# A change to a kernel

A Trainium2 kernel in raw Bass. Each change is traced through the code before it is run; then its result is given, and at the end why.

## The inputs

From the reference program:

~~~python
kernel_name = 'mk_decoder_preln_d2_seqx_r8_535db0'
~~~

The reference program's inputs, by name, type and shape:

~~~text
x: float32 [8, 128, 256]
ctx_2048: float32 [8, 128, 256]
L0_attn_W_down_kv: float32 [64, 256]
L0_attn_b_down_kv: float32 [64]
L0_attn_W_up_k: float32 [128, 64]
L0_attn_b_up_k: float32 [128]
L0_attn_W_up_v: float32 [128, 64]
L0_attn_b_up_v: float32 [128]
L0_attn_W_down_q: float32 [64, 256]
L0_attn_b_down_q: float32 [64]
L0_attn_W_up_q: float32 [128, 64]
L0_attn_b_up_q: float32 [128]
L0_attn_W_qr: float32 [1024, 64]
L0_attn_b_qr: float32 [1024]
L0_attn_W_kr: float32 [64, 256]
L0_attn_b_kr: float32 [64]
L0_attn_W_fc: float32 [256, 128]
L0_attn_b_fc: float32 [256]
L0_xattn_Wq: float32 [256, 256]
L0_xattn_Wk: float32 [256, 256]
L0_xattn_Wv: float32 [256, 256]
L0_ffn_factors: float32 [8, 256, 256]
L0_ffn_bias: float32 [256]
L1_attn_w_i: float32 [256, 256]
L1_attn_w_f: float32 [256, 256]
L1_attn_w_g: float32 [256, 256]
L1_attn_w_o: float32 [256, 256]
L1_attn_s_i: float32 [256]
L1_attn_s_f: float32 [256]
L1_attn_s_g: float32 [256]
L1_attn_s_o: float32 [256]
L1_attn_g_norm_w: float32 [256]
L1_xattn_Wq: float32 [256, 256]
L1_xattn_bq: float32 [256]
L1_xattn_Wkv: float32 [256, 512]
L1_xattn_bkv: float32 [512]
L1_xattn_Wp: float32 [256, 256]
L1_xattn_bp: float32 [256]
L1_ffn_w_router: float32 [64, 256]
L1_ffn_w_gate: float32 [64, 256, 192]
L1_ffn_w_up: float32 [64, 256, 192]
L1_ffn_w_down: float32 [64, 192, 256]
L1_ffn_w_sh_gate: float32 [256, 192]
L1_ffn_w_sh_up: float32 [256, 192]
L1_ffn_w_sh_down: float32 [192, 256]
~~~

## The kernel

This version passes the check below. Parts that the changes do not touch are left out, as marked.

~~~python
from contextlib import ExitStack
import concourse.bass as bass
from concourse import mybir
F32 = mybir.dt.float32
BF16 = mybir.dt.bfloat16
U16 = mybir.dt.uint16
U32 = mybir.dt.uint32
ALU = mybir.AluOpType
ACT = mybir.ActivationFunctionType
AX = mybir.AxisListType
P = 128
NT = 8
D = 256
KT = D // P
TOK = NT * P
BANK = 512
MAGIC = 12582912.0
LN255 = 5.541263545158426
AH, ROPE, AC = 16, 64, 8
A_SCALE = 1.0 / (16 + 64) ** 0.5
BH, BD = 32, 8
EH, ED = 16, 16
NE, TOPK, CAP, HID = 64, 4, 32, 192
NG = NE // 4
PAIR = 2 * 2 * 2 * HID + 3 * D
W_COLS = {}
# ... lines 27 to 32 left out
W_ALL = _at
B_COLS = {}
# ... lines 35 to 39 left out
B_ALL = _at
R_COLS = {}
# ... lines 42 to 45 left out
R_ALL = _at
C_COLS = {}
# ... lines 48 to 52 left out
C_ALL = _at
def program(nc, x, ctx_in, w256, w64, wup, wfc, bcol, brow, cst, factors, experts, shdown, out):
    with ExitStack() as ctx:
        def sb(name, shape, dt=F32):
            return ctx.enter_context(nc.sbuf_tensor(name, shape, dt))
        sems = {}
        def S(name):
            if name not in sems:
                sems[name] = ctx.enter_context(nc.semaphore(name))
            return sems[name]
# ... lines 63 to 66 left out
        W = sb("W", [P, KT, W_ALL])
# ... lines 68 to 76 left out
        ARENA = 32 * 1024
        ar = sb("ar", [P, ARENA])
        place = [0]
        def take(cols, dt=F32, shape=None, **kw):
            n = cols if dt == F32 else (cols + 1) // 2
            v = ar[:, place[0]:place[0] + n]
            place[0] += n
            assert place[0] <= ARENA, place[0]
            if dt != F32:
                v = v.bitcast(dt)
            return v.rearrange(shape, **kw) if shape else v
        ps = ctx.enter_context(nc.psum_tensor("ps", [P, 8 * BANK], F32))
        def bank(i, n=1):
            return ps[:, i * BANK:(i + n) * BANK]
        def w(name, kt, a=0, b=None):
            at, n = W_COLS[name]
            return W[:, kt, at + a:at + (n if b is None else b)]
        def bcol_(name, i=0):
            return bc[:, B_COLS[name][0] + i:B_COLS[name][0] + i + 1]
        def row(name):
            at, n = R_COLS[name]
            return br[:, at:at + n]
        def const(name):
            at, n = C_COLS[name]
            return cs[:, at:at + n]
        ident = const("id")
        def tok(t, n=1):
            return slice(t * P, (t + n) * P)
# ... lines 105 to 129 left out
        b_ss = take(2 * NT * BH, shape="p (s n) -> p s n", s=2)
        b_qT = take(KT * TOK, shape="p (k n) -> p k n", k=KT)
        b_kT = take(KT * TOK, shape="p (k n) -> p k n", k=KT)
        b_kM = take(KT * 4 * TOK, shape="p (k j n) -> p k j n", k=KT, j=4)
        b_v = take(NT * BH * 32, shape="p (t h d) -> p t h d", t=NT, h=BH)
        b_oT = take(2 * 512, shape="p (b n) -> p b n", b=2)
# ... lines 136 to 139 left out
        place[0] = 0
        d_f = take(KT * TOK, shape="p (k n) -> p k n", k=KT)
        d_n = take(KT * TOK, shape="p (k n) -> p k n", k=KT)
        d_i = take(KT * TOK, shape="p (k n) -> p k n", k=KT)
        d_g = take(KT * TOK, shape="p (k n) -> p k n", k=KT)
        d_u = take(KT * TOK, shape="p (k n) -> p k n", k=KT)
        d_h = take(KT * TOK, shape="p (k n) -> p k n", k=KT)
        d_sc = take(8)
        d_r = take(3 * NT, shape="p (s n) -> p s n", s=3)
        d_y = take(2 * D, shape="p (s n) -> p s n", s=2)
        place[0] = 0
        e_k4T = take(8 * TOK, BF16, "p (i n) -> p i n", i=8)
        e_q4T = take(2 * 8 * TOK, BF16, "p (s i n) -> p s i n", s=2, i=8)
        e_v = take(NT * D, BF16, "p (t d) -> p t d", t=NT)
        e_u = take(3 * 1024, U16, "p (b n) -> p b n", b=3)
# ... lines 155 to 161 left out
        e_sum = take(NT * EH)
        e_rd = take(EH)
        e_wp = take(KT * D, shape="p (k n) -> p k n", k=KT)
        e_oT = take(2 * KT * P, shape="p (b k n) -> p b k n", b=2, k=KT)
        e_end = place[0]
        e_kf = take(NT * D)
        e_r = take(NT * D)
        e_k4 = take(NT * 1024, BF16, "p (t h r d) -> p t h r d", t=NT, h=EH, r=4)
        e_vi = take(KT * TOK, BF16, "p (k n) -> p k n", k=KT)
        e_vf = take(KT * TOK, shape="p (k n) -> p k n", k=KT)
        e_qf = take(2 * D, shape="p (b d) -> p b d", b=2)
        place[0] = 0
        xg = take(2 * (D + NE), shape="p (b d) -> p b d", b=2)
        xgT = take(2 * D, shape="p (b k n) -> p b k n", b=2, k=KT)
        sg = take(2 * HID, shape="p (b d) -> p b d", b=2)
        hg = take(2 * D, shape="p (b d) -> p b d", b=2)
        hgT = take(2 * D, shape="p (b k n) -> p b k n", b=2, k=2)
        yg = take(2 * D, shape="p (b d) -> p b d", b=2)
        f_to = take(2 * TOK, shape="p (b n) -> p b n", b=2)
        f_num = take(TOK)
        f_wG = take(NT * NE, shape="p (t e) -> p t e", t=NT)
        f_mask = take(NT * 64, BF16, "p (t e) -> p t e", t=NT)
        f_Rb = take(NT * 64, BF16, "p (t e) -> p t e", t=NT)
        f_utb = take(P, BF16)
        f_oneb = take(P, BF16)
        f_pw = take(8, shape="p (b n) -> p b n", b=2)
        f_last = place[0]
        f_oh = take(NT * 4 * 64, shape="p (t k e) -> p t k e", t=NT, k=4)
        f_cmp = take(NT * 2048, BF16, "p (t g e c) -> p t g e c", t=NT, g=NG, c=CAP)
        f_rc = take(2048, BF16, "p (g e c) -> p g e c", g=NG, c=CAP)
        f_end = place[0]
        SLOTS = (ARENA - f_last) // PAIR // 2 * 2
        slots = [ar[:, ARENA - (i + 1) * PAIR:ARENA - i * PAIR] for i in range(SLOTS)]
        EARLY = (ARENA - e_end) // PAIR
        MID = (ARENA - max(e_end, f_end)) // PAIR if f_end > e_end else (ARENA - f_end) // PAIR
        assert EARLY <= MID < SLOTS
        lg = sb("lg", [P, NT, NE])
        mx = sb("mx", [P, NT, 8])
        ix = sb("ix", [P, NT, 8], U32)
        ixf = sb("ixf", [P, NT, 8])
        wsm = sb("wsm", [P, 2, NT])
        pw = sb("pw", [P, NG])
        tokr = sb("tokr", [P, NG])
        tokf = sb("tokf", [P, NG])
        toki = sb("toki", [P, NG], U32)
        shd = sb("shd", [P, 2, D])
        h_dram = nc.dram_tensor("h_dram", (TOK, D + NE), F32, kind="Internal").ap()
        LNS = 6
        ROUND = 3
        block = ctx.enter_context(nc.Block())
        def head_of(g, j):
            return 2 * j + g % 2 + 8 * (g // 2)
        def on_scalar(n):
            return n % 2 == 1
        def e_turned(eng, n):
            eng.wait_ge(S("E_uTP"), n + 1)
            if n >= 3:
                eng.wait_ge(S("E_oP"), n - 2)
            o, i = e_uT[:, n % 3, :, :].rearrange("p k n -> p (k n)"), bank(6).bitcast(U16)
            if on_scalar(n):
                eng.activation(o, i, ACT.Copy).then_inc(S("E_uT"), 1)
            else:
                eng.tensor_copy(o, i).then_inc(S("E_uT"), 1)
        @block.sync
        def _(sp):
            sp.dma_start(xs[:], x.rearrange("t p d -> p t d")).then_inc(S("x_in"), 16)
            sp.dma_start(ctxr, ctx_in.rearrange("t p d -> p t d")).then_inc(S("ctx_in"), 16)
            sp.dma_start(cs[:], cst).then_inc(S("cst_in"), 16)
            sp.dma_start(bc[:], bcol).then_inc(S("bc_in"), 16)
            n = W_COLS["bq"][0]
            sp.dma_start(W[:, :, 0:n], w256[:, :, 0:n]).then_inc(S("wA_in"), 16)
            sp.dma_start(br[:], brow.partition_broadcast(P)).then_inc(S("br_in"), 16)
            sp.wait_ge(S("ctxT"), 4)
            sp.dma_start(w64s, w64).then_inc(S("wA2_in"), 16)
            sp.dma_start(wups, wup).then_inc(S("wA2_in"), 16)
            sp.dma_start(wfcs, wfc).then_inc(S("wA2_in"), 16)
            sp.dma_start(W[:, :, n:W_ALL], w256[:, :, n:W_ALL]).then_inc(S("wB_in"), 16)
            sp.dma_start(shd[:], shdown).then_inc(S("shd_in"), 16)
            sp.wait_ge(S("A_x"), NT)
            sp.dma_start(fac, factors).then_inc(S("fac_in"), 16)
            sp.wait_ge(S("E_k4T"), 8)
            sp.wait_ge(S("E_q4T"), NT)
            sp.wait_ge(S("E_v"), 2)
            for i in range(EARLY):
                sp.dma_start(slots[i], experts[i]).then_inc(S(f"slot{i // 2}"), 16)
            sp.wait_ge(S("ln_row"), NT * LNS)
            h_rows = h_dram.rearrange("(t p) d -> p t d", p=P)
            sp.dma_start(h_rows[:, :, 0:D], hrow[:]).then_inc(S("h_out"), 16)
            for i in range(EARLY, MID):
                sp.dma_start(slots[i], experts[i]).then_inc(S(f"slot{i // 2}"), 16)
            sp.wait_ge(S("F_wG"), 1)
            sp.dma_start(h_rows[:, :, D:D + NE], f_wG).then_inc(S("h_out"), 16)
            sp.wait_ge(S("F_tokP"), 1)
            for i in range(MID, SLOTS):
                sp.dma_start(slots[i], experts[i]).then_inc(S(f"slot{i // 2}"), 16)
            for g in range(NG):
                for i in range(SLOTS + 2 * g, min(SLOTS + 2 * g + 2, NE // 2)):
                    if i % 2 == 0:
                        sp.wait_ge(S("F_yP"), g + 1)
                    sp.dma_start(slots[i % SLOTS], experts[i]).then_inc(S(f"slot{i % SLOTS // 2}"), 16)
            for t in range(NT):
                sp.wait_ge(S("F_x"), t // 2 + 1)
                sp.dma_start(out[t], xs[:, t, :]).then_inc(S("out"), 16)
            sp.wait_ge(S("out"), 16 * NT)
        @block.gpsimd
        def _(pool):
            pool.memset(eps[:, 0:1], 1e-5).then_inc(S("eps"), 1)
            pool.memset(eps[:, 1:2], 1e-6).then_inc(S("eps"), 1)
            pool.wait_ge(S("ctxT"), 4)
            pool.memset(a_v, 0.0).then_inc(S("A_v0"), 1)
            pool.wait_ge(S("A_v0"), 1)
            pool.memset(a_v[:, :, :, AC:AC + 1], 1.0).then_inc(S("A_v0"), 1)
            pool.wait_ge(S("A_kc"), 2)
            pool.wait_ge(S("cst_in"), 16)
            for j in range(4):
                pool.tensor_scalar(a_kc[:, j, :], a_kcr, const("mask")[:, j:j + 1], None,
                                   ALU.mult).then_inc(S("A_kM"), 1)
            for n in range(16):
                c, j = n // 8, n % 8
                pool.wait_ge(S("A_t"), 2 * (n + 1))
                if c == 1:
                    pool.wait_ge(S("A_S"), 2 * 4)
                b = (n % 2) * 2
                pool.tensor_tensor(a_q[:, j, :], a_t1[:, b, :], a_t1[:, b + 1, :], ALU.add).then_inc(S("A_q"), 1)
            pool.wait_ge(S("br_in"), 16)
            for t in range(NT):
                pool.tensor_tensor(xs[:, t, :], xs[:, t, :], row("fc"), ALU.add).then_inc(S("A_xb"), 1)
            pool.wait_ge(S("A_x"), NT)
            pool.memset(b_v, 0.0).then_inc(S("B_v0"), 1)
            pool.wait_ge(S("B_v0"), 1)
            pool.memset(b_v[:, :, :, BD:BD + 1], 1.0).then_inc(S("B_v0"), 1)
            pool.wait_ge(S("B_kT"), 4)
            for k in range(KT):
                for j in range(4):
                    pool.tensor_scalar(b_kM[:, k, j, :], b_kT[:, k, :], const("mask")[:, j:j + 1], None,
                                       ALU.mult).then_inc(S("B_kM"), 1)
            pool.wait_ge(S("fac_in"), 16)
            for r in range(1, 8):
                if r > 1:
                    pool.wait_ge(S("C_fac"), r - 1)
                pool.tensor_tensor(fac[:, 0, :], fac[:, 0, :], fac[:, r, :], ALU.add).then_inc(S("C_fac"), 1)
            pool.wait_ge(S("D_x"), NT)
            pool.memset(e_k4[:, :, :, 3, :], 0.0).then_inc(S("E_0"), 1)
            pool.wait_ge(S("E_0"), 1)
            for s in range(2):
                if s:
                    pool.wait_ge(S("E_0"), 2)
                r = slice(64 * (1 - s), 64 * (1 - s) + 64)
                pool.memset(e_q4T[r, s, :, :], 0.0).then_inc(S("E_0"), 1)
            pool.wait_ge(S("E_x"), NT)
            pool.iota(f_rc, [[0, NG], [0, 4], [1, CAP]], base=0, channel_multiplier=0,
                      allow_small_or_imprecise_dtypes=True).then_inc(S("F_num"), 1)
            pool.wait_ge(S("F_num"), 1)
            pool.iota(f_num, [[1, TOK]], base=0, channel_multiplier=0,
                      allow_small_or_imprecise_dtypes=True).then_inc(S("F_num"), 1)
            pool.wait_ge(S("F_toki"), 1)
            pool.wait_ge(S("h_out"), 32)
            for g in range(NG):
                if g >= 2:
                    pool.wait_ge(S("F_xgP"), g - 1)
                    pool.wait_ge(S("F_pw"), g - 1)
                pool.indirect_dma_start(xg[:, g % 2, :], None, h_dram,
                                        bass.IndirectOffsetOnAxis(ap=toki[:, g:g + 1], axis=0)
                                        ).then_inc(S(f"F_xg{g % 2}"), 16)
        @block.tensor
        def _(pe):
            def mm(o, l, r, start=True, stop=True, **kw):
                return pe.matmul(o, l, r, start=start, stop=stop, **kw)
            def to_columns(src, n, wait):
                for c in range(2):
                    for t in range(4 * c, 4 * c + 4):
                        wait(t)
                        for k in range(KT):
                            i = pe.transpose(bank(2 * c + k)[:, tok(t % 4)], src[:, t, k * P:(k + 1) * P], ident)
                            if t % 4 == 3:
                                i.then_inc(S(n), 1)
            def norm_columns(k):
                def wait(t):
                    pe.wait_ge(S("ln_row"), NT * k + t + 1)
                to_columns(hrow if k != ROUND else hrow, "ln_T", wait)
            pe.wait_ge(S("cst_in"), 16)
            pe.wait_ge(S("ctx_in"), 16)
            to_columns(ctxr, "ctx_P", lambda t: None)
            pe.wait_ge(S("ctxT"), 4)
            norm_columns(0)
            pe.wait_ge(S("wA_in"), 16)
            pe.wait_ge(S("hT"), 4)
            def columns(name, a, b, src, c, o, n=None):
                for k in range(KT):
                    i = mm(o, w(name, k, a, b), src[:, k, 512 * c:512 * c + 512], k == 0, k == KT - 1)
                if n:
                    i.then_inc(S(n), 1)
# ... lines 354 to 373 left out
            def rotated(c):
                for j in range(8):
                    n = 8 * c + j
                    b = 2 * (n % 2)
                    if n >= 2:
                        pe.wait_ge(S("A_t"), 2 * (n - 1))
                    mm(bank(b), w64s[0:64, tok(j)], a_cq[0:64, 512 * c:512 * c + 512]).then_inc(S("A_qP"), 1)
                    mm(bank(b + 1), w64s[64:128, tok(j)], a_cq[64:128, 512 * c:512 * c + 512],
                       tile_position=(64, 0)).then_inc(S("A_qP"), 1)
# ... lines 383 to 396 left out
            def a_turn(b, u):
                pe.wait_ge(S("A_p"), 2 * b + u + 1)
                for g in (2 * u, 2 * u + 1):
                    n = 4 * b + g
                    if n >= 2:
                        pe.wait_ge(S("A_pT"), n - 1)
                    for j in range(4):
                        i = pe.transpose(bank(g % 2)[:, tok(j)], a_p[:, b % 2, 4 * g + j, :], ident)
                    i.then_inc(S("A_pTP"), 1)
            def a_values(b):
                if b > 0:
                    pe.wait_ge(S("A_oT"), b)
                for g in range(4):
                    pe.wait_ge(S("A_pT"), 4 * b + g + 1)
                    for j in range(4):
                        i = mm(bank(2)[32 * j:32 * j + 32, tok(g)], a_v[:, b, head_of(g, j), :],
                               a_pT[:, g, tok(j)], tile_position=(0, 32 * j))
                i.then_inc(S("A_oP"), 1)
            def a_out1(b):
                pe.wait_ge(S("A_oT"), b + 1)
                if b > 0:
                    pe.wait_ge(S("A_o2T"), b)
                for g in range(4):
                    i = pe.transpose(bank(3)[:, tok(g)], a_oT[:, tok(g)], ident)
                i.then_inc(S("A_o1P"), 1)
            def a_out2(b):
                pe.wait_ge(S("A_o"), b + 1)
                pe.transpose(bank(3)[:, 0:P], a_o, ident).then_inc(S("A_o2P"), 1)
            for half in range(2):
                if half == 1:
# ... lines 427 to 474 left out
            def b_scores(n):
                t, f, u = n // 4, n // 2 % 2, n % 2
                if n >= 2:
                    pe.wait_ge(S("B_e"), n - 1)
                for j in range(4):
                    for g in (2 * u, 2 * u + 1):
                        r = slice(32 * g, 32 * g + 32)
                        i = mm(bank(g)[:, tok(j)], b_kM[r, f, j, tok(t)], b_qT[r, f, tok(t)],
                               tile_position=(32 * g, 0))
                i.then_inc(S("B_S"), 1)
            def b_values(n):
                t, f, u = n // 4, n // 2 % 2, n % 2
                m = n // 2
                pe.wait_ge(S("B_e"), n + 1)
                if u == 0 and m >= 2:
                    pe.wait_ge(S("B_oT"), m - 1)
                for g in (2 * u, 2 * u + 1):
                    for j in range(4):
                        i = mm(bank(4 + m % 2)[32 * j:32 * j + 32, tok(g)], b_v[:, t, 16 * f + 4 * g + j, :],
                               b_e[:, n % 4, 4 * (g % 2) + j, :], tile_position=(0, 32 * j))
                i.then_inc(S("B_oP"), 1)
            def b_out(m):
                pe.wait_ge(S("B_oT"), m + 1)
                if m >= 2:
                    pe.wait_ge(S("B_o"), m - 1)
                for g in range(4):
                    i = pe.transpose(bank(6 + m % 2)[:, tok(g)], b_oT[:, m % 2, tok(g)], ident)
                i.then_inc(S("B_o1P"), 1)
# ... lines 503 to 571 left out
            def e_q_turn(t):
                pe.wait_ge(S("E_q4"), t + 1)
                if t >= 2:
                    pe.wait_ge(S("E_q4T"), t - 1)
                    pe.wait_ge(S("E_q4o"), t - 1)
                for i8 in range(8):
                    i = pe.transpose(bank(6 + t % 2).bitcast(BF16)[:, tok(i8)],
                                     e_q4[:, t % 2, 2 * i8:2 * i8 + 2, :, :].rearrange("p h r d -> p (h r d)"), idb[:])
                i.then_inc(S("E_q4TP"), 1)
# ... lines 581 to 591 left out
            def e_scores(n):
                t, h = n // EH, n % EH
                if n >= 3:
                    pe.wait_ge(S("E_u"), n - 2)
                for c in range(2):
                    i = mm(bank(2 * (n % 3) + c), e_q4T[:, h % 2, h // 2, tok(t)],
                           e_k4T[:, h // 2, 512 * c:512 * c + 512])
                i.then_inc(S("E_S"), 1)
            def e_turn(n):
                pe.wait_ge(S("E_u"), n + 1)
                if n >= 1:
                    pe.wait_ge(S("E_uT"), n)
                for k in range(NT):
                    i = pe.transpose(bank(6).bitcast(BF16)[:, tok(k)], e_u[:, n % 3, tok(k)].bitcast(BF16), idb[:])
                i.then_inc(S("E_uTP"), 1)
            def e_values(n):
                t, h = n // EH, n % EH
                pe.wait_ge(S("E_uT"), n + 1)
                if h == 0 and t > 0:
                    pe.wait_ge(S("E_o"), t)
                for k in range(NT):
                    i = mm(bank(7)[:, ED * h:ED * h + ED], e_uT[:, n % 3, k, :], e_v[:, k, ED * h:ED * h + ED],
                           k == 0, k == NT - 1)
                i.then_inc(S("E_oP"), 1)
            N = NT * EH
# ... lines 617 to 628 left out
            def e_project(t):
                pe.wait_ge(S("E_oT"), t + 1)
                if t >= 2:
                    pe.wait_ge(S("E_x"), t - 1)
                for k in range(KT):
                    i = mm(bank(2 + t % 2)[:, 0:D], e_oT[:, t % 2, k, :], e_wp[:, k, :], k == 0, k == 1)
                i.then_inc(S("E_P"), 1)
            for t in range(NT):
                if t >= 2:
                    pe.wait_ge(S("E_oT"), t - 1)
                for k in range(KT):
                    i = pe.transpose(bank(t % 2)[:, tok(k)], hrow[:, t, k * P:(k + 1) * P], ident)
                i.then_inc(S("E_oTP"), 1)
                if t >= 1:
# ... lines 643 to 651 left out
            def shared_up(t):
                if t >= 2:
                    pe.wait_ge(S("F_hh"), t - 1)
                for k in range(KT):
                    i = mm(bank(t % 2)[:, 0:2 * HID], hT[:, k, tok(t)], w("sgu", k), k == 0, k == 1)
                i.then_inc(S("F_shP"), 1)
            def turn_hidden(n):
                pe.wait_ge(S("F_hh"), n + 1)
                if n:
                    pe.wait_ge(S("F_hT"), n)
                for k in range(2):
                    i = pe.transpose(bank(2)[:, tok(k)], hg[:, n % 2, k * P:(k + 1) * P], ident)
                i.then_inc(S("F_hTP"), 1)
                pe.wait_ge(S("F_hT"), n + 1)
            def to_stream(t):
                return bank(4 + t // 2)[:, (t % 2) * D:(t % 2) * D + D]
            def shared_down(t):
                turn_hidden(t)
                b = t % 2
                mm(to_stream(t), hgT[:, b, 0, :], shd[:, 0, :], t % 2 == 0, False, skip_group_check=True)
                mm(to_stream(t), hgT[0:64, b, 1, :], shd[0:64, 1, :], False, False, skip_group_check=True)
            shared_up(0)
            for t in range(NT):
                if t + 1 < NT:
                    shared_up(t + 1)
                shared_down(t)
                if t == 1:
                    pe.wait_ge(S("F_mask"), NT)
                    pe.wait_ge(S("F_cb"), 2)
                    for a in range(NT):
                        for b in range(a + 1):
                            i = mm(bank(3)[:, 64 * a:64 * a + 64], f_oneb if b < a else f_utb, f_mask[:, b, :],
                                   b == 0, b == a)
                    i.then_inc(S("F_RP"), 1)
            pe.wait_ge(S("F_cmp"), NT)
            for g in range(NG):
                for t in range(NT):
                    i = mm(bank(3)[:, 2 * g:2 * g + 1],
                           f_cmp[:, t, g, :, :].rearrange("p e c -> p (e c)"), f_oneb[:, 0:1],
                           t == 0, t == NT - 1)
            i.then_inc(S("F_tokP"), 1)
            def x_turn(g):
                pe.wait_ge(S(f"F_xg{g % 2}"), 16 * (g // 2 + 1))
                if g >= 1:
                    pe.wait_ge(S("F_xgT"), g)
                for k in range(KT):
                    i = pe.transpose(bank(2)[:, tok(2 + k)], xg[:, g % 2, k * P:(k + 1) * P], ident)
                i.then_inc(S("F_xgP"), 1)
            def experts_up(g):
                pe.wait_ge(S("F_xgT"), g + 1)
                if g >= 2:
                    pe.wait_ge(S("F_hh"), NT + g - 1)
                pe.wait_ge(S(f"slot{2 * g % SLOTS // 2}"), 32 * (2 * g // SLOTS + 1))
                for k in range(KT):
                    for e in range(4):
                        s = slots[(2 * g + e // 2) % SLOTS]
                        at = (e % 2) * 4 * HID + k * 2 * HID
                        i = mm(bank(g % 2)[32 * e:32 * e + 32, 0:2 * HID], xgT[:, g % 2, k, 32 * e:32 * e + 32],
                               s[:, at:at + 2 * HID], k == 0, k == 1, tile_position=(0, 32 * e),
                               skip_group_check=True)
                i.then_inc(S("F_upP"), 1)
            def experts_down(g):
                turn_hidden(NT + g)
                if g >= 2:
                    pe.wait_ge(S("F_y"), g - 1)
                if g == 0:
                    pe.wait_ge(S("F_toki"), 1)
                b = (NT + g) % 2
                o = bank(3)[:, (g % 2) * D:(g % 2) * D + D]
                for e in range(4):
                    s = slots[(2 * g + e // 2) % SLOTS]
                    at = 8 * HID + (e % 2) * D
                    mm(o[32 * e:32 * e + 32, 0:D], hgT[:, b, 0, 32 * e:32 * e + 32], s[:, at:at + D], True, False,
                       tile_position=(0, 32 * e), skip_group_check=True)
                for e in range(4):
                    s = slots[(2 * g + e // 2) % SLOTS]
                    r = slice(64 * (e % 2), 64 * (e % 2) + 64)
                    at = 8 * HID + 2 * D
                    i = mm(o[32 * e:32 * e + 32, 0:D], hgT[r, b, 1, 32 * e:32 * e + 32], s[r, at:at + D], False, True,
                           tile_position=(64 * (e % 2), 32 * e), skip_group_check=True)
                i.then_inc(S("F_yP"), 1)
            def to_tokens(g):
                pe.wait_ge(S("F_y"), g + 1)
                pe.wait_ge(S("F_to"), g + 1)
                for t in range(NT):
                    i = mm(to_stream(t), f_to[:, g % 2, tok(t)], yg[:, g % 2, :], False, g == NG - 1,
                           skip_group_check=True)
                    if g == NG - 1 and t % 2:
                        i.then_inc(S("F_allP"), 1)
                i.then_inc(S("F_toP"), 1) if g < NG - 1 else None
            x_turn(0)
            experts_up(0)
            for g in range(NG):
                if g + 1 < NG:
                    x_turn(g + 1)
                    experts_up(g + 1)
                if g >= 1:
                    to_tokens(g - 1)
                experts_down(g)
            to_tokens(NG - 1)
        @block.scalar
        def _(act):
            def copy(o, i, n, scale=1.0):
                return act.activation(o, i, ACT.Copy, scale=scale).then_inc(S(n), 1)
            def norm_sd(k):
                act.wait_ge(S("ln_mv"), NT * (k + 1))
                act.activation(sd[:], mv[:, :, 1], ACT.Sqrt, bias=eps[:, 0:1]).then_inc(S("ln_sd"), 1)
            def norm_T(k):
                for n in (0, 2):
                    act.wait_ge(S("ln_T"), 4 * k + n + 1)
                    c = n // 2
                    copy(hT[:, 0, 512 * c:512 * c + 512], bank(n), "hT")
            act.wait_ge(S("eps"), 2)
            for n in (0, 2):
                act.wait_ge(S("ctx_P"), n + 1)
                copy(ctxT[:, 0, 512 * (n // 2):512 * (n // 2) + 512], bank(n), "ctxT")
            norm_sd(0)
            norm_T(0)
# ... lines 770 to 783 left out
            def a_exp(b, u):
                act.wait_ge(S("A_nm"), 2 * b + u + 1)
                if b >= 2:
                    act.wait_ge(S("A_pTP"), 4 * (b - 2) + 2 * u + 2)
                for g in (2 * u, 2 * u + 1):
                    for j in range(4):
                        h = 4 * g + j
                        i = act.activation(a_p[:, b % 2, h, :], bank(4 + g)[:, tok(j)], ACT.Exp,
                                           bias=a_nm[:, b, h:h + 1])
                i.then_inc(S("A_p"), 1)
            def a_pT_copy(b, g):
                act.wait_ge(S("A_pTP"), 4 * b + g + 1)
                if b > 0:
                    act.wait_ge(S("A_oP"), b)
                copy(a_pT[:, g, :], bank(g % 2), "A_pT")
            for b in range(NT):
                a_exp(b, 0)
# ... lines 801 to 813 left out
            def b_part(s, t, ready, done):
                act.wait_ge(S(ready), t + 1)
                n = NT * s + t
                act.activation(b_raw[:, s, t, :], bank(4 + t % 4)[:, 0:D], ACT.Copy)
                if n >= 4:
                    act.wait_ge(S("B_ss"), n - 3)
                act.activation(b_sq[:, n % 4, :], bank(4 + t % 4)[:, 0:D], ACT.Square).then_inc(S(done), 1)
# ... lines 821 to 843 left out
            def d_out(buf, k, c):
                return buf[:, k, 512 * c:512 * c + 512]
# ... lines 846 to 863 left out
            for i8 in range(8):
                act.wait_ge(S("E_k4TP"), i8 + 1)
                copy(e_k4T[:, i8, :], bank(6 + i8 % 2).bitcast(BF16), "E_k4T")
            norm_sd(4)
            norm_T(4)
            for t in range(NT):
                act.wait_ge(S("E_q4TP"), t + 1)
                copy(e_q4T[0:64, 0, :, tok(t)],
                     bank(6 + t % 2).bitcast(BF16)[0:64].rearrange("p (i n) -> p i n", i=8), "E_q4T")
            for n in range(NT * EH):
# ... lines 874 to 877 left out
                act.activation(e_u[:, n % 3, :], bank(2 * (n % 3), 2), ACT.Exp, bias=e_bi[:, n:n + 1],
                               scale=e_sq[:, t, h:h + 1], accum_out=e_sum[:, n:n + 1]).then_inc(S("E_u"), 1)
                if n >= 1 and on_scalar(n - 1):
                    e_turned(act, n - 1)
            if on_scalar(NT * EH - 1):
                e_turned(act, NT * EH - 1)
            for t in range(NT):
                act.wait_ge(S("E_oTP"), t + 1)
                if t >= 2:
                    act.wait_ge(S("E_P"), t - 1)
                copy(e_oT[:, t % 2, :, :], bank(t % 2)[:, 0:D].rearrange("p (k n) -> p k n", k=KT), "E_oT")
            norm_sd(5)
            norm_T(5)
            act.wait_ge(S("F_df"), 1)
            act.activation(f_wG, f_wG, ACT.Exp).then_inc(S("F_ex"), 1)
            def x_T(g):
                act.wait_ge(S("F_xgP"), g + 1)
                if g >= 2:
                    act.wait_ge(S("F_upP"), g - 1)
                copy(xgT[:, g % 2, :, :], bank(2)[:, D:2 * D].rearrange("p (k n) -> p k n", k=KT), "F_xgT")
            def y_rows(g):
                act.wait_ge(S("F_yP"), g + 1)
                if g >= 2:
                    act.wait_ge(S("F_toP"), g - 1)
                copy(yg[:, g % 2, :], bank(3)[:, (g % 2) * D:(g % 2) * D + D], "F_y")
            for n in range(NT + NG):
                if n == NT:
                    x_T(0)
                if n < NT:
                    act.wait_ge(S("F_shP"), n + 1)
                    b = bank(n % 2)
                else:
                    act.wait_ge(S("F_upP"), n - NT + 1)
                    b = bank((n - NT) % 2)
                if n >= 2:
                    act.wait_ge(S("F_hh"), n - 1)
                act.activation(sg[:, n % 2, :], b[:, 0:HID], ACT.Silu).then_inc(S("F_silu"), 1)
                if n >= NT and n - NT + 1 < NG:
                    x_T(n - NT + 1)
                if n >= NT + 1:
                    y_rows(n - NT - 1)
            y_rows(NG - 1)
        @block.vector
        def _(dve):
            step = [0]
            def link(i):
                step[0] += 1
                i.then_inc(S("dve_step"), 1)
                dve.wait_ge(S("dve_step"), step[0])
            def norm(k):
                for t in range(NT):
                    i = dve.bn_stats(st[:, t, :], xs[:, t, :])
                link(i)
                for t in range(NT):
# ... lines 932 to 953 left out
            dve.wait_ge(S("cst_in"), 16)
            dve.tensor_copy(idb[:], ident)
            for n in (1, 3):
                dve.wait_ge(S("ctx_P"), n + 1)
# ... lines 958 to 962 left out
            def table(name, n=4):
                return const(name).unsqueeze(1).to_broadcast([P, n, P])
            def rows4(v):
                return v.rearrange("p (b n) -> p b n", b=4)
# ... lines 967 to 1002 left out
            def a_out_T(b):
                dve.wait_ge(S("A_oP"), b + 1)
                if b > 0:
                    dve.wait_ge(S("A_o1P"), b)
                dve.tensor_copy(a_oT, bank(2)).then_inc(S("A_oT"), 1)
            def a_out(b):
                dve.wait_ge(S("A_o1P"), b + 1)
                o = bank(3).rearrange("p (h d) -> p h d", d=32)
                link(dve.reciprocal(a_rd, o[:, :, AC]))
                dve.tensor_tensor(a_o.rearrange("p (h d) -> p h d", d=AC), o[:, :, 0:AC],
                                  a_rd.unsqueeze(2).to_broadcast([P, AH, AC]), ALU.mult).then_inc(S("A_o"), 1)
                dve.wait_ge(S("A_o2P"), b + 1)
                dve.tensor_copy(a_o2T[:, tok(b)], bank(3)[:, 0:P]).then_inc(S("A_o2T"), 1)
# ... lines 1016 to 1057 left out
            def b_turn(m):
                dve.wait_ge(S("B_oP"), 2 * m + 2)
                if m >= 2:
                    dve.wait_ge(S("B_o1P"), m - 1)
                dve.tensor_copy(b_oT[:, m % 2, :], bank(4 + m % 2)).then_inc(S("B_oT"), 1)
            def b_norm(m):
                t, f = m // 2, m % 2
                dve.wait_ge(S("B_o1P"), m + 1)
                o = bank(6 + m % 2).rearrange("p (h d) -> p h d", d=32)
                link(dve.reciprocal(b_rd[:, m % 2, :], o[:, :, BD]))
                dve.tensor_tensor(b_o[:, m % 2, :].rearrange("p (h d) -> p h d", d=BD), o[:, :, 0:BD],
                                  b_rd[:, m % 2, :].unsqueeze(2).to_broadcast([P, 16, BD]),
                                  ALU.mult).then_inc(S("B_o"), 1)
                dve.wait_ge(S("B_o"), m + 1)
                v = xs[:, t, f * P:(f + 1) * P]
                dve.tensor_tensor(v, v, b_o[:, m % 2, :], ALU.add).then_inc(S("B_x"), 1)
# ... lines 1074 to 1120 left out
            dve.tensor_scalar(d_r[:, 0, :], bank(0)[:, 0:2 * NT].rearrange("p (t s) -> p t s", s=2)[:, :, 0],
                              1.0 / D, None, ALU.mult).then_inc(S("D_ms"), 1)
            dve.wait_ge(S("D_sd"), 1)
            link(dve.reciprocal(d_r[:, 2, :], d_r[:, 1, :]))
# ... lines 1125 to 1131 left out
            def by_head(v):
                return v.rearrange("p (h d) -> p h d", d=ED)
# ... lines 1134 to 1141 left out
            def over(v):
                return v.unsqueeze(2).to_broadcast([P, NT * EH, ED])
# ... lines 1144 to 1157 left out
            for k in range(KT):
                link(dve.tensor_scalar(e_vf[:, k, :], e_vf[:, k, :], e_sv[:, 4 + k:5 + k], MAGIC, ALU.mult, ALU.add))
                dve.tensor_scalar(e_vi[:, k, :], e_vf[:, k, :], MAGIC, None, ALU.subtract).then_inc(S("E_vi"), 1)
                dve.tensor_scalar(e_wp[:, k, :], w("ep", k), e_sv[:, 2 + k:3 + k], None,
                                  ALU.mult).then_inc(S("E_wp"), 1)
# ... lines 1163 to 1167 left out
            def e_q_odd(t):
                dve.wait_ge(S("E_q4TP"), t + 1)
                dve.tensor_copy(e_q4T[64:128, 1, :, tok(t)], bank(6 + t % 2).bitcast(BF16)[64:128].rearrange(
                    "p (i n) -> p i n", i=8)).then_inc(S("E_q4o"), 1)
# ... lines 1172 to 1195 left out
            def e_max(n):
                t, h = n // EH, n % EH
                dve.wait_ge(S("E_S"), n + 1)
                link(dve.tensor_reduce(e_nm[:, n:n + 1], bank(2 * (n % 3), 2), AX.X, ALU.max, negate=True))
                dve.tensor_scalar(e_bi[:, n:n + 1], e_nm[:, n:n + 1], e_sq[:, t, h:h + 1], LN255, ALU.mult,
                                  ALU.add).then_inc(S("E_bi"), 1)
            def e_norm(t):
                dve.wait_ge(S("E_oP"), EH * (t + 1))
                link(dve.reciprocal(e_rd, e_sum[:, t * EH:(t + 1) * EH]))
                dve.tensor_tensor(by_head(hrow[:, t, :]), by_head(bank(7)[:, 0:D]),
                                  e_rd.unsqueeze(2).to_broadcast([P, EH, ED]), ALU.mult).then_inc(S("E_o"), 1)
            N = NT * EH
# ... lines 1208 to 1221 left out
            norm(5)
            dve.tensor_copy(f_utb, const("ut")).then_inc(S("F_cb"), 1)
            dve.memset(f_oneb, 1.0).then_inc(S("F_cb"), 1)
            dve.wait_ge(S("F_lgP"), 1)
# ... lines 1226 to 1231 left out
            link(i)
            dve.tensor_tensor(f_wG, lg[:], mx[:, :, 0:1].to_broadcast([P, NT, NE]),
                              ALU.subtract).then_inc(S("F_df"), 1)
            link(dve.tensor_copy(ixf[:], ix[:]))
            for t in range(NT):
                i = dve.tensor_tensor(f_oh[:, t, :, :], const("iote").unsqueeze(1).to_broadcast([P, 4, NE]),
                                      ixf[:, t, 0:4].unsqueeze(2).to_broadcast([P, 4, NE]), ALU.is_equal)
            link(i)
            for t in range(NT):
                with nc.allow_low_precision("zeros and ones"):
                    dve.tensor_reduce(f_mask[:, t, :], f_oh[:, t, :, :].rearrange("p k e -> p e k"), AX.X,
                                      ALU.add).then_inc(S("F_mask"), 1)
            dve.wait_ge(S("F_ex"), 1)
            dve.wait_ge(S("F_mask"), NT)
            link(dve.tensor_tensor(f_wG, f_wG, f_mask, ALU.mult))
            link(dve.tensor_reduce(wsm[:, 0, :], f_wG, AX.X, ALU.add))
            link(dve.reciprocal(wsm[:, 1, :], wsm[:, 0, :]))
            dve.tensor_tensor(f_wG, f_wG, wsm[:, 1, :].unsqueeze(2).to_broadcast([P, NT, NE]),
                              ALU.mult).then_inc(S("F_wG"), 1)
            def hidden(n):
                dve.wait_ge(S("F_silu"), n + 1)
                if n >= 2:
                    dve.wait_ge(S("F_hTP"), n - 1)
                b = bank(n % 2)
                dve.tensor_tensor(hg[:, n % 2, 0:HID], sg[:, n % 2, :], b[:, HID:2 * HID], ALU.mult)
                dve.tensor_tensor(hg[:, n % 2, HID:D], sg[:, n % 2, P:HID], b[:, HID + P:2 * HID],
                                  ALU.mult).then_inc(S("F_hh"), 1)
            def hidden_T(n):
                dve.wait_ge(S("F_hTP"), n + 1)
                dve.tensor_copy(hgT[:, n % 2, :, :], bank(2)[:, 0:D].rearrange("p (k n) -> p k n",
                                                                               k=2)).then_inc(S("F_hT"), 1)
            def ranks():
                dve.wait_ge(S("F_RP"), 1)
                with nc.allow_low_precision("whole numbers up to 64"):
                    i = dve.tensor_scalar(f_Rb, bank(3).rearrange("p (t e) -> p t e", t=NT), 64.0, None, ALU.min)
                link(i)
                dve.wait_ge(S("F_num"), 1)
                for t in range(NT):
                    r = f_Rb[:, t, :].rearrange("p (g e) -> p g e", e=4).unsqueeze(3).to_broadcast([P, NG, 4, CAP])
                    dve.tensor_tensor(f_cmp[:, t, :, :, :], r, f_rc, ALU.is_le).then_inc(S("F_cmp"), 1)
            for t in range(NT):
                hidden(t)
                hidden_T(t)
                if t == 1:
                    ranks()
            dve.wait_ge(S("F_tokP"), 1)
            link(dve.tensor_copy(tokr[:], bank(3)[:, 0:2 * NG].rearrange("p (g s) -> p g s", s=2)[:, :, 0]))
            link(dve.tensor_scalar(tokf[:], tokr[:], float(TOK - 1), None, ALU.min))
            dve.tensor_copy(toki[:], tokf[:]).then_inc(S("F_toki"), 1)
            dve.wait_ge(S("F_num"), 2)
            for g in range(NG):
                hidden(NT + g)
                hidden_T(NT + g)
                dve.wait_ge(S(f"F_xg{g % 2}"), 16 * (g // 2 + 1))
                link(dve.tensor_tensor(f_pw[:, g % 2, :], xg[:, g % 2, D + 4 * g:D + 4 * g + 4], const("pm"), ALU.mult))
                dve.tensor_reduce(pw[:, g:g + 1], f_pw[:, g % 2, :], AX.X, ALU.add).then_inc(S("F_pw"), 1)
                dve.wait_ge(S("F_pw"), g + 1)
                if g >= 2:
                    dve.wait_ge(S("F_toP"), g - 1)
                dve.tensor_scalar(f_to[:, g % 2, :], f_num, tokr[:, g:g + 1], pw[:, g:g + 1], ALU.is_equal,
                                  ALU.mult).then_inc(S("F_to"), 1)
            for b in range(NT // 2):
                dve.wait_ge(S("F_allP"), b + 1)
                v = xs[:, 2 * b:2 * b + 2, :].rearrange("p t d -> p (t d)")
                dve.tensor_tensor(v, v, bank(4 + b), ALU.add).then_inc(S("F_x"), 1)
def _tables():
    import numpy as np
    theta = (1.0 / 10000.0 ** (np.arange(0, ROPE, 2, dtype=np.float32) / np.float32(ROPE))).astype(np.float32)
    ang = np.arange(P, dtype=np.float32)[:, None] * theta[None, :]
    c = np.repeat(np.sin(ang), 2, axis=-1).T.astype(np.float32)
    s = np.repeat(np.cos(ang), 2, axis=-1).T.astype(np.float32)
    s[0::2] *= -1
    c, s = np.concatenate([c, c]), np.concatenate([s, s])
    k = np.float32(A_SCALE)
    mask = (np.arange(P)[:, None] // 8 % 4 == np.arange(4)[None, :]).astype(np.float32)
    pm = (np.arange(P)[:, None] // CAP == np.arange(4)[None, :]).astype(np.float32)
    iote = np.broadcast_to(np.arange(NE, dtype=np.float32), (P, NE))
    return np.ascontiguousarray(np.concatenate(
        [np.eye(P, dtype=np.float32), np.triu(np.ones((P, P), np.float32)), c * k, s * k, c, s, mask, pm, iote,
         np.ones((P, 1), np.float32)], axis=1))
def kernel(**inputs):
# ... lines 1313 to 1316 left out
    def rows(m):
        return m.reshape(KT, P, -1).transpose(1, 0, 2)
# ... lines 1319 to 1338 left out
    def column(v, n=1):
        return v.reshape(n, -1).T
# ... lines 1341 to 1363 left out
    args = [nc.dram_tensor(k, v.shape, F32, kind="ExternalInput").ap() for k, v in arrays.items()]
    args.append(nc.dram_tensor("out_0", (NT, P, D), F32, kind="ExternalOutput").ap())
# ... lines 1366 to 1369 left out
~~~

## The check

Each version is built for the chip and then run in the instruction-level simulator with its race detector on. The run must end, and the outputs must be finite and agree with the reference within bounds. A version can fail by a data race, a semaphore race, a deadlock, NaN or inf, wrong values, a read of memory that it has not written, or a refusal by the build. The simulator fills memory that was never written with NaN and refuses most reads of bytes that still belong to an earlier tile. The race detector takes semaphore waits and drains, with what follows from them, as order. Queue order serves between TensorE's matmuls and transposes, except in the row-tile case below; on another engine it does not order a compute instruction's write after an earlier compute instruction's read, whatever the distance. It also counts as data races, when nothing orders them, two engines on one PSUM bank and 32-partition quadrant, reads included; two matmuls from different row tiles of one tiling mode into one bank and quadrant; and two Pool instructions in which different Q7 cores both read or both write the same 16 partitions, the cores being counted from each operand's start partition. A wait on an engine's compute instruction covers its earlier compute instructions. Most reads of SBUF or PSUM bytes last written under another tensor's name are refused, padding included.

## Change 1, to the kernel above

~~~diff
--- before.py
+++ after.py
@@ -171,13 +171,13 @@
         e_vf = take(KT * TOK, shape="p (k n) -> p k n", k=KT)
         e_qf = take(2 * D, shape="p (b d) -> p b d", b=2)
         place[0] = 0
-        xg = take(2 * (D + NE), shape="p (b d) -> p b d", b=2)
-        xgT = take(2 * D, shape="p (b k n) -> p b k n", b=2, k=KT)
+        xg = take(4 * (D + NE), shape="p (b d) -> p b d", b=4)
+        xgT = take(3 * D, shape="p (b k n) -> p b k n", b=3, k=KT)
         sg = take(2 * HID, shape="p (b d) -> p b d", b=2)
         hg = take(2 * D, shape="p (b d) -> p b d", b=2)
         hgT = take(2 * D, shape="p (b k n) -> p b k n", b=2, k=2)
         yg = take(2 * D, shape="p (b d) -> p b d", b=2)
-        f_to = take(2 * TOK, shape="p (b n) -> p b n", b=2)
+        f_to = take(3 * TOK, shape="p (b n) -> p b n", b=3)
         f_num = take(TOK)
         f_wG = take(NT * NE, shape="p (t e) -> p t e", t=NT)
         f_mask = take(NT * 64, BF16, "p (t e) -> p t e", t=NT)
@@ -317,12 +317,12 @@
             pool.wait_ge(S("F_toki"), 1)
             pool.wait_ge(S("h_out"), 32)
             for g in range(NG):
-                if g >= 2:
-                    pool.wait_ge(S("F_xgP"), g - 1)
-                    pool.wait_ge(S("F_pw"), g - 1)
-                pool.indirect_dma_start(xg[:, g % 2, :], None, h_dram,
+                if g >= 4:
+                    pool.wait_ge(S("F_xgP"), g - 3)
+                    pool.wait_ge(S("F_pw"), g - 3)
+                pool.indirect_dma_start(xg[:, g % 4, :], None, h_dram,
                                         bass.IndirectOffsetOnAxis(ap=toki[:, g:g + 1], axis=0)
-                                        ).then_inc(S(f"F_xg{g % 2}"), 16)
+                                        ).then_inc(S(f"F_xg{g % 4}"), 16)
         @block.tensor
         def _(pe):
             def mm(o, l, r, start=True, stop=True, **kw):
@@ -662,11 +662,10 @@
                 for k in range(2):
                     i = pe.transpose(bank(2)[:, tok(k)], hg[:, n % 2, k * P:(k + 1) * P], ident)
                 i.then_inc(S("F_hTP"), 1)
-                pe.wait_ge(S("F_hT"), n + 1)
             def to_stream(t):
                 return bank(4 + t // 2)[:, (t % 2) * D:(t % 2) * D + D]
             def shared_down(t):
-                turn_hidden(t)
+                pe.wait_ge(S("F_hT"), t + 1)
                 b = t % 2
                 mm(to_stream(t), hgT[:, b, 0, :], shd[:, 0, :], t % 2 == 0, False, skip_group_check=True)
                 mm(to_stream(t), hgT[0:64, b, 1, :], shd[0:64, 1, :], False, False, skip_group_check=True)
@@ -674,7 +673,9 @@
             for t in range(NT):
                 if t + 1 < NT:
                     shared_up(t + 1)
-                shared_down(t)
+                turn_hidden(t)
+                if t:
+                    shared_down(t - 1)
                 if t == 1:
                     pe.wait_ge(S("F_mask"), NT)
                     pe.wait_ge(S("F_cb"), 2)
@@ -683,6 +684,7 @@
                             i = mm(bank(3)[:, 64 * a:64 * a + 64], f_oneb if b < a else f_utb, f_mask[:, b, :],
                                    b == 0, b == a)
                     i.then_inc(S("F_RP"), 1)
+            shared_down(NT - 1)
             pe.wait_ge(S("F_cmp"), NT)
             for g in range(NG):
                 for t in range(NT):
@@ -691,11 +693,12 @@
                            t == 0, t == NT - 1)
             i.then_inc(S("F_tokP"), 1)
             def x_turn(g):
-                pe.wait_ge(S(f"F_xg{g % 2}"), 16 * (g // 2 + 1))
+                pe.wait_ge(S(f"F_xg{g % 4}"), 16 * (g // 4 + 1))
+                pe.wait_ge(S("F_hT"), NT + max(g - 2, 0))
                 if g >= 1:
                     pe.wait_ge(S("F_xgT"), g)
                 for k in range(KT):
-                    i = pe.transpose(bank(2)[:, tok(2 + k)], xg[:, g % 2, k * P:(k + 1) * P], ident)
+                    i = pe.transpose(bank(2)[:, tok(2 + k)], xg[:, g % 4, k * P:(k + 1) * P], ident)
                 i.then_inc(S("F_xgP"), 1)
             def experts_up(g):
                 pe.wait_ge(S("F_xgT"), g + 1)
@@ -706,14 +709,14 @@
                     for e in range(4):
                         s = slots[(2 * g + e // 2) % SLOTS]
                         at = (e % 2) * 4 * HID + k * 2 * HID
-                        i = mm(bank(g % 2)[32 * e:32 * e + 32, 0:2 * HID], xgT[:, g % 2, k, 32 * e:32 * e + 32],
+                        i = mm(bank(g % 2)[32 * e:32 * e + 32, 0:2 * HID], xgT[:, g % 3, k, 32 * e:32 * e + 32],
                                s[:, at:at + 2 * HID], k == 0, k == 1, tile_position=(0, 32 * e),
                                skip_group_check=True)
                 i.then_inc(S("F_upP"), 1)
             def experts_down(g):
-                turn_hidden(NT + g)
-                if g >= 2:
-                    pe.wait_ge(S("F_y"), g - 1)
+                pe.wait_ge(S("F_hT"), NT + g + 1)
+                if g >= 1:
+                    pe.wait_ge(S("F_y"), g)
                 if g == 0:
                     pe.wait_ge(S("F_toki"), 1)
                 b = (NT + g) % 2
@@ -734,17 +737,21 @@
                 pe.wait_ge(S("F_y"), g + 1)
                 pe.wait_ge(S("F_to"), g + 1)
                 for t in range(NT):
-                    i = mm(to_stream(t), f_to[:, g % 2, tok(t)], yg[:, g % 2, :], False, g == NG - 1,
+                    i = mm(to_stream(t), f_to[:, g % 3, tok(t)], yg[:, g % 2, :], False, g == NG - 1,
                            skip_group_check=True)
                     if g == NG - 1 and t % 2:
                         i.then_inc(S("F_allP"), 1)
                 i.then_inc(S("F_toP"), 1) if g < NG - 1 else None
             x_turn(0)
+            x_turn(1)
             experts_up(0)
             for g in range(NG):
+                if g + 2 < NG:
+                    x_turn(g + 2)
                 if g + 1 < NG:
-                    x_turn(g + 1)
                     experts_up(g + 1)
+                pe.wait_ge(S("F_xgT"), min(g + 3, NG))
+                turn_hidden(NT + g)
                 if g >= 1:
                     to_tokens(g - 1)
                 experts_down(g)
@@ -892,9 +899,9 @@
             act.activation(f_wG, f_wG, ACT.Exp).then_inc(S("F_ex"), 1)
             def x_T(g):
                 act.wait_ge(S("F_xgP"), g + 1)
-                if g >= 2:
-                    act.wait_ge(S("F_upP"), g - 1)
-                copy(xgT[:, g % 2, :, :], bank(2)[:, D:2 * D].rearrange("p (k n) -> p k n", k=KT), "F_xgT")
+                if g >= 3:
+                    act.wait_ge(S("F_upP"), g - 2)
+                copy(xgT[:, g % 3, :, :], bank(2)[:, D:2 * D].rearrange("p (k n) -> p k n", k=KT), "F_xgT")
             def y_rows(g):
                 act.wait_ge(S("F_yP"), g + 1)
                 if g >= 2:
@@ -903,6 +910,7 @@
             for n in range(NT + NG):
                 if n == NT:
                     x_T(0)
+                    x_T(1)
                 if n < NT:
                     act.wait_ge(S("F_shP"), n + 1)
                     b = bank(n % 2)
@@ -912,10 +920,10 @@
                 if n >= 2:
                     act.wait_ge(S("F_hh"), n - 1)
                 act.activation(sg[:, n % 2, :], b[:, 0:HID], ACT.Silu).then_inc(S("F_silu"), 1)
-                if n >= NT and n - NT + 1 < NG:
-                    x_T(n - NT + 1)
                 if n >= NT + 1:
                     y_rows(n - NT - 1)
+                if n >= NT and n - NT + 2 < NG:
+                    x_T(n - NT + 2)
             y_rows(NG - 1)
         @block.vector
         def _(dve):
@@ -1279,17 +1287,21 @@
             link(dve.tensor_scalar(tokf[:], tokr[:], float(TOK - 1), None, ALU.min))
             dve.tensor_copy(toki[:], tokf[:]).then_inc(S("F_toki"), 1)
             dve.wait_ge(S("F_num"), 2)
+            def place_weights(g):
+                dve.wait_ge(S(f"F_xg{g % 4}"), 16 * (g // 4 + 1))
+                link(dve.tensor_tensor(f_pw[:, g % 2, :], xg[:, g % 4, D + 4 * g:D + 4 * g + 4], const("pm"), ALU.mult))
+                dve.tensor_reduce(pw[:, g:g + 1], f_pw[:, g % 2, :], AX.X, ALU.add).then_inc(S("F_pw"), 1)
+                dve.wait_ge(S("F_pw"), g + 1)
+                if g >= 3:
+                    dve.wait_ge(S("F_toP"), g - 2)
+                dve.tensor_scalar(f_to[:, g % 3, :], f_num, tokr[:, g:g + 1], pw[:, g:g + 1], ALU.is_equal,
+                                  ALU.mult).then_inc(S("F_to"), 1)
+            place_weights(0)
             for g in range(NG):
                 hidden(NT + g)
                 hidden_T(NT + g)
-                dve.wait_ge(S(f"F_xg{g % 2}"), 16 * (g // 2 + 1))
-                link(dve.tensor_tensor(f_pw[:, g % 2, :], xg[:, g % 2, D + 4 * g:D + 4 * g + 4], const("pm"), ALU.mult))
-                dve.tensor_reduce(pw[:, g:g + 1], f_pw[:, g % 2, :], AX.X, ALU.add).then_inc(S("F_pw"), 1)
-                dve.wait_ge(S("F_pw"), g + 1)
-                if g >= 2:
-                    dve.wait_ge(S("F_toP"), g - 1)
-                dve.tensor_scalar(f_to[:, g % 2, :], f_num, tokr[:, g:g + 1], pw[:, g:g + 1], ALU.is_equal,
-                                  ALU.mult).then_inc(S("F_to"), 1)
+                if g + 1 < NG:
+                    place_weights(g + 1)
             for b in range(NT // 2):
                 dve.wait_ge(S("F_allP"), b + 1)
                 v = xs[:, 2 * b:2 * b + 2, :].rearrange("p t d -> p (t d)")
~~~

### Trace

1. Hunks in diff order.
 - Arena: `xg` 2→4 buffers, `xgT` 2→3, `f_to` 2→3; every later F offset, `f_last`, `f_end` and `MID` move.
 - Pool: gather g goes to `xg[g % 4]`, semaphores F_xg0..3, waits lag four.
 - PE `turn_hidden`: its trailing F_hT wait goes; `shared_down(t)` waits F_hT t+1 and runs one trip late (bank 2, hgT, banks 4–7).
 - PE `x_turn`: new F_hT wait, `xg[g % 4]`; `experts_up` reads `xgT[g % 3]`.
 - PE `experts_down`: F_hT NT+g+1, F_y g; `to_tokens` reads `f_to[g % 3]`.
 - PE main loop: x_turn two ahead, an F_xgT wait, then `turn_hidden`.
 - Scalar: `x_T` triple-buffered, two ahead, after `y_rows`.
 - Vector: `place_weights` one group ahead.

2. Arena sums, in fp32 columns. New ends: xg 1280, xgT 2048, sg 2432, hg 2944, hgT 3456, yg 3968, f_to 7040, f_num 8064, f_wG 8576, f_mask 8832, f_Rb 9088, the two bf16 vectors 9216, f_pw 9224 = f_last. f_oh ends at 11272, f_cmp 19464, f_rc 20488 = f_end. PAIR = 1536 + 768 = 2304. SLOTS = 23544 // 2304 = 10, as before (25464 // 2304 = 11, rounded to 10). Slot 9 starts at 9728, above 9224.

3. Does `assert EARLY <= MID < SLOTS` still hold? Both branches of MID reduce to (32768 − f_end) // 2304: formerly 14200 gave 6, now 12280 gives 5. EARLY is 6 only if e_end ≤ 18944. Printed takes reach 14848 after `e_u`. Lines 155–161 are partly decisive and left out. Names used but not otherwise taken have shapes fixed by their use: e_uT 1536, e_q4 1024 (bf16, two buffers of 1024), and e_sq, e_nm, e_bi at 128 each. That gives 17792; then e_sum, e_rd, e_wp, e_oT add 1168, making 18960 without `e_sv`. If all of these sit there, EARLY = 13808 // 2304 = 5, by a margin of 16 columns, and anything more raises e_end. The assert then reads 5 <= 5 < 10. This is a reconstruction, so some doubt remains.

4. Slot loading with MID = 5. The middle loop is empty; slots 5..9 load after F_tokP. Slot 5 spans 18944–21248 and covers f_rc, but F_tokP follows the PE wait `F_cmp` NT, which covers DVE's reads of f_rc and f_oh, and the PE reads of f_cmp. Slot 4 starts at 21248, above f_end. `slot2` still collects two increments, 32. Refills wait on F_yP g+1, which covers both up and down reads of group g.

5. Do moved F buffers hit live E data? f_rc and f_num are written after E_x NT; DVE writes come after its own E part; gathers follow F_toki. All name the one tensor `ar`. E reads of these regions precede E_x, so this closes there.

6. Shared phase. PE order is turn(0), turn(1), down(0), ranks, turn(2), down(1) … turn(7), down(6), down(7). Bank 2: turn(n) waits F_hT n, so DVE's previous read is over. hgT: hidden_T(2) overwrites hgT[0], read by down(0); it waits F_hTP 3, from turn(2), issued after down(0). The Trainium skill's TensorE page has matmuls complete in program order, so that increment covers down(0). Likewise hidden_T(9) waits turn(9), after down(7). hg is held by `F_hTP` n-1. Rank matmuls need F_mask, made before DVE's hidden loop; DVE's `ranks()` follows hidden_T(1), which needs only turn(1). No cycle.

7. Bank 2 in the expert phase: three engines, where the Trainium skill's PSUM page makes reader against reader a collision too. x_turn(0) waits F_hT 8. x_turn(1) waits F_xgT 1. At g=0, x_turn(2) waits F_hT 8 and F_xgT 2; before turn(8), `pe.wait_ge(S("F_xgT"), min(g + 3, NG))` demands 3, so x_T(2) has read. At g=1, x_turn(3) waits F_hT 9, so hidden_T(8) has read, and F_xgT 3; turn(9) waits F_xgT 4. At g=7, x_turn(9) waits F_hT 15 and F_xgT 9. At g=15 no x_turn remains and F_xgT is 16. DVE and Scalar reads of bank 2 alternate through PE.

8. Could moving `x_T` behind `y_rows` deadlock? At n=9 Scalar does silu(9), y_rows(0), x_T(3). PE at g=1 needs F_xgT 4; y_rows(0) needs F_yP 1, given at g=0. At n=11, y_rows(2) needs F_yP 3 and F_toP 1, from PE g=2 and g=1; PE needs x_T(5) at g=3. At the end PE g=13 needs F_xgT 16, x_T(15) at n=21 after y_rows(12); F_yP 13 and F_toP 11 are already past. The last y_rows(15) follows experts_down(15). No loop forms.

9. Ring sizes. x_T(3) overwrites xgT[0] after F_upP 1. place_weights(3) overwrites f_to[0] after F_toP 1, which to_tokens(0) gives at g=1; DVE reaches it after hidden_T(10), itself after PE g=2's turn. Gather 4 waits F_xgP 1 and F_pw 1, closing both readers of xg[0], PE and DVE. place_weights(0) already ran, so x_turn(4) at g=2 is served. f_pw's reuse is behind the `F_pw` g+1 wait.

10. Is a gather semaphore shared by two DMAs in flight, a case the Trainium skill's DMA page warns of? F_xg0 serves gathers 0, 4, 8, 12; each next one follows F_xgP, which follows the preceding full 16. Waits are 16·(g // 4 + 1). This closes.

11. Banks 0, 1 and 3. experts_up(2) waits F_hh 9, after silu(8) and hidden(8). x_turn's F_hT 8 precedes experts_up(0) and (1), so banks 0 and 1 are free of hidden(6) and (7). experts_down(0) waits F_toki, past the tokr read; experts_down(1) waits F_y 1, so y_rows(0) has left bank 3. yg and banks 4–7 keep their order and flags: start only on even shared_down.

12. Values: f_to[g % 3], xg[g % 4] and xgT[g % 3] agree between every writer and reader, and hgT parity is unchanged. Operand kinds are unchanged as well. The riskiest access is turn_hidden's write to bank 2 beside Scalar's x_T, closed by the F_xgT min(g + 3, NG) wait. The only remaining doubt is the assert of step 3 with its unseen takes. The forecast is a pass.

Verdict before the run: it passes the check (chance of passing: 88 in 100).

### Result

The version passed the check.

## Why change 1 passed

A near version failed with a data race:

~~~text
PsumBankConflict: PSUM bank conflict (core 0): PE WRITE(ps) and the earlier Activation READ(ps) both use PSUM bank 2, partitions 0-31, and nothing orders them: the earlier instruction is Activation instruction #501 and engine PE is only synchronized with Activation instructions through #500.
Prior Instruction I-7180 : ACT Activation wait:S[F_xgP]>=3 out=[dt.float32@ar_set+1792:[[32768, 128], [1, 256]]] in=[dt.float32@ps_set+1280:[[4096, 128], [1, 256]], 0, 1, 0] func=ActivationFunctionType.Copy  update:S[F_xgT]++1
[cut]
~~~

From that version to this one:

~~~diff
--- before.py
+++ after.py
@@ -695,4 +695,5 @@
             def x_turn(g):
                 pe.wait_ge(S(f"F_xg{g % 4}"), 16 * (g // 4 + 1))
+                pe.wait_ge(S("F_hT"), NT + max(g - 2, 0))
                 if g >= 1:
                     pe.wait_ge(S("F_xgT"), g)
@@ -715,6 +716,6 @@
             def experts_down(g):
                 pe.wait_ge(S("F_hT"), NT + g + 1)
-                if g >= 2:
-                    pe.wait_ge(S("F_y"), g - 1)
+                if g >= 1:
+                    pe.wait_ge(S("F_y"), g)
                 if g == 0:
                     pe.wait_ge(S("F_toki"), 1)
@@ -750,4 +751,5 @@
                 if g + 1 < NG:
                     experts_up(g + 1)
+                pe.wait_ge(S("F_xgT"), min(g + 3, NG))
                 turn_hidden(NT + g)
                 if g >= 1:
@@ -919,8 +921,8 @@
                     act.wait_ge(S("F_hh"), n - 1)
                 act.activation(sg[:, n % 2, :], b[:, 0:HID], ACT.Silu).then_inc(S("F_silu"), 1)
+                if n >= NT + 1:
+                    y_rows(n - NT - 1)
                 if n >= NT and n - NT + 2 < NG:
                     x_T(n - NT + 2)
-                if n >= NT + 1:
-                    y_rows(n - NT - 1)
             y_rows(NG - 1)
         @block.vector
~~~

The weakest place is PSUM bank 2, which x_turn, x_T, turn_hidden and hidden_T share across three engines. Before the change, only `x_turn(g + 1)` was pending, and `experts_up(g + 1)` waits F_xgT g+2, so its x_T had read bank 2 before `turn_hidden(NT + g)`. With x_turn two ahead, that wait falls one short: at g=0 it asks for 2 while x_T(2) may still be reading.

`pe.wait_ge(S("F_xgT"), min(g + 3, NG))` asks for 3 there, 4 at g=1, and closes the gap. Different columns do not help: the Trainium skill's PSUM page and the check both count bank and quadrant.

The near version lacked that wait. Its message names an Activation read with `wait:S[F_xgP]>=3`, from ps+1280 (bank 2, columns 256 up) to ar+1792, which is xgT buffer 2 (1280 + 512): x_T(2). PE was synchronized through #500, likely silu(8), reached through F_silu and F_hh; x_T(2) is #501. The PE side is cut, likely the first transpose of turn_hidden(8). The deciding rule comes from the message and the check; that a chip would collide there was not run.

The trace in hindsight. The forecast was right. Step 7 decided it: "before turn(8), `pe.wait_ge(S("F_xgT"), min(g + 3, NG))` demands 3, so x_T(2) has read"; step 12 named the same access and line as riskiest. Step 3, and through it step 4's "The middle loop is empty", rested on left-out takes: the reconstruction 18960 against 18944, 16 columns of margin. The pass settles that EARLY does not exceed 5, since MID is 12280 // 2304 = 5 and the assert held; the exact e_end stays unseen. It also settles, for the simulator, that moving x_T behind y_rows does not deadlock, as step 8 argued.

To carry over. When a software pipeline is deepened so that one more producer step is issued before another writer of the same PSUM bank and quadrant, recount the wait that used to cover the last reader: it, or another wait in front of that writer, must cover the new last reader, even if the columns differ.
